# A change to a kernel

A Trainium2 kernel in raw Bass for eight cores. Each change is traced through the code before it is run; then its result is given, and at the end why.

## The inputs

The reference program's inputs, by name, type and shape, before any split over the cores:

~~~text
x: float32 [4, 256, 256]
ctx_1024: float32 [4, 256, 128]
L0_attn_Wqkv: float32 [768, 256]
L0_attn_WO: float32 [256, 256]
L0_xattn_Wq: float32 [128, 128]
L0_xattn_bq: float32 [128]
L0_xattn_Wk: float32 [128, 128]
L0_xattn_bk: float32 [128]
L0_ffn_weight: float32 [256, 256]
L0_ffn_bias: float32 [256]
L1_attn_Wq: float32 [2048, 256]
L1_attn_Wk: float32 [512, 256]
L1_attn_Wv: float32 [512, 256]
L1_attn_Wo: float32 [256, 2048]
L1_xattn_in_proj_w: float32 [256, 128]
L1_xattn_conv_w: float32 [256, 4]
L1_xattn_conv_b: float32 [256]
L1_xattn_x_proj_w: float32 [40, 256]
L1_xattn_dt_proj_w: float32 [256, 8]
L1_xattn_dt_proj_b: float32 [256]
L1_xattn_A_log: float32 [256, 16]
L1_xattn_D: float32 [256]
L1_ffn_input2: float32 [256, 256]
L1_ffn_scale: float32 []
L1_ffn_scale1: float32 []
~~~

## The kernel

This version passes the check below. Parts that the changes do not touch are left out, as marked.

~~~python
from contextlib import ExitStack
import numpy as np
import concourse.bass as bass
from concourse import mybir
P = 128
BATCH, T, D = 4, 256, 256
CORES = 8
TT = T // P
KD = D // P
C = 128
H = 16
DH0 = D // H
SPLIT = 4
PAIRS = H // 2
DH1, KVH = 128, 4
GROUP = H // KVH
DI, DS, DC, DR = 256, 16, 4, 8
EH = DI // P
SN = 4
GROUPS = DS // SN
UNITS = EH * GROUPS
ROW_B, ROW_C = 32, 64
ROWS = ROW_C + DS
LN_EPS, Q_EPS = 1e-5, 1e-8
ROUND = 1.5 * 2.0 ** 23
QB = 127.0
F8_MAX, F8_MIN_EXP = 448.0, 2.0 ** -6
F8_ROUND = 1.5 * 2.0 ** 20
F8_OVER = float(np.finfo(np.float32).max) / (F8_MAX + 16.0)
N_ROPE0 = TT * 2 * DH0
COLS = EH * (DC + DS + 3) + 2
AT_ROPE0, AT_IDENT = 0, N_ROPE0
EARLY = N_ROPE0 + P
AT_CAUSAL, AT_PICK, AT_HALF, AT_COLS = 0, P, P + TT * P, P + TT * P + TT
LATE = AT_COLS + COLS
ALU = mybir.AluOpType
ACT = mybir.ActivationFunctionType
F32, F32R, BF16, I32 = mybir.dt.float32, mybir.dt.float32r, mybir.dt.bfloat16, mybir.dt.int32
AX_X = mybir.AxisListType.X
LAG_T, LAG_V = 2, 3
WARM = {"loads": 6, "rope": 7, "drain": 2, "attn_out": 12, "quant": 28, "ffn": 20, "end": 15, "float8": 22}
HEAD_WARM = {1: 1, 2: 2, 3: 2, 4: 2, 5: 1, 6: 1, 7: 2, 8: 2, 9: 2, 10: 2, 11: 2, 12: 2, 13: 2, 14: 2, 15: 2, 16: 2, 17: 1}
AT0 = {"energy": 1, "ctx_max": 2, "ctx_exp": 3, "weights": 4, "ctx_norm": 5, "ctx_T": 6, "silu": 5, "ssm_x": 9, "ssm_dt": 11,
       "soft_in": 12, "float8": 16}
OUT_APART = [13, 15]
# ... lines 46 to 48 left out
    def __init__(self, ap, full, free, jobs):
        self.ap, self.full, self.free = ap, full, free
        self.names = [j if isinstance(j, str) else j[0] for j in jobs]
        self.drains = [1 if isinstance(j, str) else j[1] for j in jobs]
    def filled(self, job):
        return self.names.index(job) + 1
    def before(self, job):
        return sum(self.drains[:self.names.index(job)])
    def after(self, job):
        return sum(self.drains[:self.names.index(job) + 1])
class Steps:
    def __init__(self):
        self.n = 0
    def next(self):
        self.n += 1
        return self.n
def decoder_kernel(nc, dram, out):
    with ExitStack() as ctx:
        def sb(name, shape, dt=F32):
            return ctx.enter_context(nc.sbuf_tensor(name, shape, dt))
        def sem(name):
            return ctx.enter_context(nc.semaphore(name))
        def bank(name, jobs):
            ap = ctx.enter_context(nc.psum_tensor(name, [P, 512], F32))
            return Bank(ap, sem(name + "_full"), sem(name + "_free"), jobs)
# ... lines 74 to 79 left out
        half = late[:, AT_HALF:AT_COLS]
# ... lines 81 to 107 left out
        f1_scale = sb("f1_scale", [P, 2])
# ... lines 109 to 118 left out
        f1_out = sb("f1_out", [P, 4])
# ... lines 120 to 123 left out
        f8_x = turn[:, 0:3 * D].rearrange("p (c n) -> p c n", c=3)
# ... lines 125 to 166 left out
        probs1 = sb("probs1", [P, 3, TT, T])
        f8_w = probs1[:, :, :, :].rearrange("p c t n -> p c (t n)")
        conv_in = sb("conv_in", [P, EH, DC - 1 + T])
        conv = sb("conv", [P, EH, T])
        u = sb("u", [P, EH, T])
        x_dbl = sb("x_dbl", [ROWS, T])
        delta = sb("delta", [P, EH, T])
        du = sb("du", [P, EH, T])
        decay = sb("decay", [P, 2, SN, T])
        drive = sb("drive", [P, 2, SN, T])
        tap = sb("tap", [P, EH, T])
        y_part = sb("y_part", [P, 3, P])
        y_sum = sb("y_sum", [P, EH, P])
        y_half = sb("y_half", [P, EH, P])
        x4 = sb("x4", [P, TT, D])
        z, z_exp, z_sig, zy, gated, z_rows = (probs1[:, k // 2, k % 2, :].rearrange("p (e t) -> p e t", e=EH) for k in range(6))
        x5 = sb("x5", [P, D])
        xq1 = sb("xq1", [P, D], BF16)
        xq1T = sb("xq1T", [P, KD, P], BF16)
        x6 = sb("x6", [P, 1, D])
        resid = sb("resid", [P, TT, D])
        stats = sb("stats", [P, TT, 6])
        mean = sb("mean", [P, TT, 2])
        rstd = sb("rstd", [P, TT])
        root = sb("root", [P, 2, TT])
        guess = sb("guess", [P, 2, TT])
        heads0 = [[f"head{h}" for h in range(H) if h % 3 == r] for r in range(3)]
        heads1 = [[f"b_head{h}" for h in range(H) if h % 2 == r] for r in range(2)]
        work = [bank("work0", ["ctx_qk", "energy", "ctx_T", "ssm_x", "ssm_dt", ("attn_out", 0), ("ctx_out", 0),
                               "ffn", "q0", "k1", "q3", "q4", "q6"] + [f"out{h}" for h in OUT_APART] + ["ffn_c"]),
                bank("work1", ["q1", "q2", "k23", "q5", "q7", "end"])]
        sc = [bank("sc0", ["qk0"] + heads0[0] + [("attn_out", 0), ("ctx_out", 0), "ffn"] + heads1[0]),
              bank("sc1", ["qk1"] + heads0[1] + heads1[1]),
              bank("sc2", ["ssm_in", "qkT2", "qkT5"] + heads0[2] + [("wo", 0)])]
        tp = [bank("tp0", ["qkT0", "qkT3", "qkT6"] + [f"head{h}" for h in range(0, H, 2)] + ["attn_T", "x1_T", "xq_T", "x3_T", "v1_0"]
                   + [f"b_head{h}" for h in range(0, H, 2)] + [("gate_T", 0)]),
              bank("tp1", ["qkT1", "qkT4", "qkT7"] + [f"head{h}" for h in range(1, H, 2)] + ["attn_T", "x1_T", "tern_T", "xq_T", "x3_T", "v1_1"]
                   + [f"b_head{h}" for h in range(1, H, 2)] + ["xq_T_c"])]
        ov = bank("ov", ["v", ("attn", 0), "gamma", "k0"] + [f"out{h}" for h in range(H) if h not in OUT_APART])
        row_bank = [work[0], sc[0]]
        out_bank = [work[0] if h in OUT_APART else ov for h in range(H)]
        q_bank = [work[0] if f"q{p}" in work[0].names else work[1] for p in range(PAIRS)]
# ... lines 209 to 213 left out
        high0, rot0, split0, other_rows = sem("high0"), sem("rot0"), sem("split0"), sem("other_rows")
        max0, max1 = sem("max0"), sem("max1")
        xmax, xattn_ready = sem("xmax"), sem("xattn_ready")
        attn0_ready = sem("attn0_ready")
        x1_ready, x2_ready, xq0_ready, x3_ready, x4_ready = (sem(n) for n in ("x1_ready", "x2_ready", "xq0_ready", "x3_ready", "x4_ready"))
        tern_ready, a_exp, a_ready = sem("tern_ready"), sem("a_exp"), sem("a_ready")
        gamma_sums, gamma_ready, soft_added = sem("gamma_sums"), sem("gamma_ready"), sem("soft_added")
        inv1_ready, norm1 = sem("inv1_ready"), sem("norm1")
        var_ready, log_ready, guess_ready = sem("var_ready"), sem("log_ready"), sem("guess_ready")
        squares_ready = sem("squares_ready")
        time_scaled = sem("time_scaled")
        conv_ready, conv_exp, u_ready = sem("conv_ready"), sem("conv_exp"), sem("u_ready")
        soft_abs, soft_exp, soft_ln, du_ready = sem("soft_abs"), sem("soft_exp"), sem("soft_ln"), sem("du_ready")
        decay_ready, drive_ready, state_ready, state_used = (sem(n) for n in ("decay_ready", "drive_ready", "state_ready", "state_used"))
        y_summed = sem("y_summed")
        z_ready, z_exp_ready, gated_ready, x6_ready = (sem(n) for n in ("z_ready", "z_exp_ready", "gated_ready", "x6_ready"))
        xq1_ready, f1q_ready = sem("xq1_ready"), sem("f1q_ready")
        dve_step, pool_step = sem("dve_step"), sem("pool_step")
        scratch = nc.dram_tensor("rows_scratch", [2, DS * T], F32).ap()
        ROOTS = ["norm_1", "norm_2", "quant", "norm_3", "norm_4", "norm_5", "norm_6"]
        def nth_root(name):
            return ROOTS.index(name) + 1
        def flat(ap):
            return ap.rearrange("p t d -> p (t d)")
        block = ctx.enter_context(nc.Block())
        @block.sync
        def _(sp):
            def load(group, dst, src):
                sp.dma_start(dst, src).then_inc(s_w[group], 16)
            kp = "(k p) n -> p k n"
            for k in range(KD):
# ... lines 245 to 277 left out
            def mm(out_, lhsT, rhs, first, last):
                return pe.matmul(out_, lhsT, rhs, start=first, stop=last)
            def transposes(dst, blocks, idn):
                for k, blk in enumerate(blocks):
                    ins = pe.transpose(dst[:, k * P:(k + 1) * P], blk, idn)
                return ins
            def tiles_T(src):
                return [src[:, t, k * P:(k + 1) * P] for k in range(KD) for t in range(TT)]
            def wait_free(bk, job):
                if bk.before(job):
                    pe.wait_ge(bk.free, bk.before(job))
            def keep_warm(place):
                for _ in range(place if isinstance(place, int) else WARM[place]):
                    mm(work[1].ap[:, :], zeros[:, 0:P], zeros[:, :], True, True)
            def project_qk0(t):
                for k in range(KD):
                    pe.wait_ge(s_w[f"qk_{k}"], 32)
                    ins = mm(sc[t].ap[:, :], xT[:, k, t * P:(t + 1) * P], w_qk0[:, k, :], k == 0, k == KD - 1)
                ins.then_inc(sc[t].full, 1)
            def rows_out(bk, lhsT, rhs):
                for t in range(TT):
                    for k in range(KD):
                        ins = mm(bk.ap[:, t * D:(t + 1) * D], lhsT[:, k, t * P:(t + 1) * P], rhs[:, k, :],
                                 k == 0, k == KD - 1)
                return ins
            def ctx_qk():
                pe.wait_ge(s_w["ctx"], 32)
                for c in range(2):
                    ins = mm(work[0].ap[:, c * T:(c + 1) * T], w_ctx[:, c * C:(c + 1) * C], ctxT[:, :], True, True)
                ins.then_inc(work[0].full, 1)
            def ssm_in():
                for e in range(EH):
                    ins = mm(sc[2].ap[:, e * T:(e + 1) * T], w_ctx[:, 2 * C + e * P:2 * C + (e + 1) * P], ctxT[:, :], True, True)
                ins.then_inc(sc[2].full, 1)
            def energy():
                wait_free(work[0], "energy")
                for t in range(TT):
                    ins = mm(work[0].ap[:, t * T:(t + 1) * T], xqk[:, 0, t * P:(t + 1) * P], xqk[:, 1, :], True, True)
                ins.then_inc(work[0].full, 1)
            def ctx_T():
                pe.wait_ge(xattn_ready, 1)
                wait_free(work[0], "ctx_T")
                transposes(work[0].ap, tiles_T(xattn), ident).then_inc(work[0].full, 1)
            def ssm_x():
                pe.wait_ge(u_ready, 1)
                pe.wait_ge(s_w["ssm"], 32)
                wait_free(work[0], "ssm_x")
                for e in range(EH):
                    ins = mm(work[0].ap[0:ROWS, 0:T], w_x[:, e, :], u[:, e, :], e == 0, e == EH - 1)
                ins.then_inc(work[0].full, 1)
            def ssm_dt():
                wait_free(work[0], "ssm_dt")
                for e in range(EH):
                    ins = mm(work[0].ap[:, e * T:(e + 1) * T], w_dt[:, e * P:(e + 1) * P], x_dbl[0:DR, :], True, True)
                ins.then_inc(work[0].full, 1)
            def tern_T():
                pe.wait_ge(tern_ready, 1)
                wait_free(tp[1], "tern_T")
                for k in range(KD):
                    for n in range(KD):
                        ins = pe.transpose(tp[1].ap[:, 0:D].bitcast(BF16)[:, k * D + n * P:k * D + (n + 1) * P],
                                           w_tern[:, n, k * P:(k + 1) * P], ident_h[:, :])
                ins.then_inc(tp[1].full, 1)
            def gamma_rows():
                pe.wait_ge(tern_ready, 1)
                wait_free(ov, "gamma")
                for n in range(KD):
                    ins = mm(ov.ap[:, n * P:(n + 1) * P], ones[:, :], gdiag[:, n, :], True, True)
                ins.then_inc(ov.full, 1)
            def qk_transposes(p):
                bk = qkT_bank[p]
                wait_free(bk, f"qkT{p}")
                blocks = [qk_split[:, t, c, 2 * p:2 * p + 2, :, :].rearrange("p h s d -> p (h s d)")
                          for c in range(2) for t in range(TT)]
                transposes(bk.ap, blocks, ident).then_inc(bk.full, 1)
# ... lines 353 to 363 left out
            def probs_T_a(h):
                bk = tp[h % 2]
                pe.wait_ge(sc[h % 3].free, sc[h % 3].after(f"head{h}"))
                wait_free(bk, f"head{h}")
                transposes(bk.ap, [probs0[:, h % 3, k * P:(k + 1) * P] for k in range(3)], ident).then_inc(bk.full, 1)
# ... lines 369 to 380 left out
            def add_first(bk, job, src):
                wait_free(bk, job)
                mm(bk.ap[:, :], ident, flat(src[:, :, :]), True, False)
            def rows_first(job, src):
                for t, bk in enumerate(row_bank):
                    wait_free(bk, job)
                    mm(bk.ap[:, 0:D], ident, src[:, t, :], True, False)
            def rows_add(job, lhsT, rhs, alone=False):
                for t, bk in enumerate(row_bank):
                    for k in range(KD):
                        if t == 0:
                            wait_T(job, k)
                        ins = mm(bk.ap[:, 0:D], lhsT[:, k, t * P:(t + 1) * P], rhs[:, k, :], alone and k == 0, k == KD - 1)
                    ins.then_inc(bk.full, 1)
# ... lines 395 to 405 left out
            def wait_T(job, k):
                pe.wait_ge(tp[k].free, tp[k].after(job))
            def project_k(groups, bk, job):
                wait_free(bk, job)
                for j, g in enumerate(groups):
                    for k in range(KD):
                        if job == "k0":
                            wait_T("x3_T", k)
                        ins = mm(bk.ap[:, j * T:(j + 1) * T], w_k1[:, k, g * DH1:(g + 1) * DH1],
                                 x3T[:, k, :], k == 0, k == KD - 1)
                ins.then_inc(bk.full, 1)
            def project_v(t):
                wait_free(tp[t], f"v1_{t}")
                for k in range(KD):
                    ins = mm(tp[t].ap[:, :], x3T[:, k, t * P:(t + 1) * P], w_v1[:, k, :], k == 0, k == KD - 1)
                ins.then_inc(tp[t].full, 1)
            def project_q(p):
                bk = q_bank[p]
                wait_free(bk, f"q{p}")
                for j in range(2):
                    for k in range(KD):
                        ins = mm(bk.ap[:, j * T:(j + 1) * T], w_q1[:, k, (2 * p + j) * DH1:(2 * p + j + 1) * DH1],
                                 x3T[:, k, :], k == 0, k == KD - 1)
                ins.then_inc(bk.full, 1)
# ... lines 430 to 441 left out
            def probs_T_b(h):
                pe.wait_ge(norm1, h + 1)
                wait_free(tp[h % 2], f"b_head{h}")
                transposes(tp[h % 2].ap, [probs1[:, h % 3, t, k * P:(k + 1) * P] for k in range(TT) for t in range(TT)],
                           ident).then_inc(tp[h % 2].full, 1)
# ... lines 447 to 457 left out
            def attn_out_b(h):
                pe.wait_ge(out_bank[h].free, out_bank[h].after(f"out{h}"))
                for t in range(TT):
                    ins = mm(sc[2].ap[:, t * D:(t + 1) * D], attn1T[:, h, t * P:(t + 1) * P], w_o1[:, h, :], False,
                             h == H - 1 and t == TT - 1)
                if h == H - 1:
                    ins.then_inc(sc[2].full, 1)
# ... lines 465 to 569 left out
        def _(act):
            def copy(dst, src, scale=1.0):
                return nc.scalar.activation(dst, src, ACT.Copy, scale=scale)
            def drain(bk, job, dst, src=None):
                act.wait_ge(bk.full, bk.filled(job))
                copy(dst, bk.ap[:, :] if src is None else src).then_inc(bk.free, 1)
            def first_half(job, dst):
                drain(tp[0], job, dst[:, 0, :], tp[0].ap[:, 0:P].bitcast(BF16) if dst.dtype == BF16 else tp[0].ap[:, 0:T])
            def inverse_root(name, src, scale, bias, tiles=TT):
                n = nth_root(name)
                nc.scalar.activation(guess[:, 0, 0:tiles], src, ACT.Ln, scale=scale, bias=bias).then_inc(log_ready, 1)
                act.wait_ge(log_ready, n)
                nc.scalar.activation(guess[:, 1, 0:tiles], guess[:, 0, 0:tiles], ACT.Exp, scale=-0.5).then_inc(guess_ready, 1)
            def root_of_variance(name, tiles=TT):
                act.wait_ge(var_ready, sum(r != "quant" for r in ROOTS[:nth_root(name)]))
                inverse_root(name, mean[:, 0:tiles, 1], 1.0, eps[:, 0:1], tiles)
            def high_a(t):
                act.wait_ge(rot0, t + 1)
                rot = qk_rot[:, t, :].rearrange("p (c h d) -> p c h d", c=2, d=DH0)
                for c in range(2):
                    dst = qk_split[:, t, c, :, 0:2, :] if c == 0 else qk_split[:, t, c, :, 0:3:2, :]
                    src = rot[:, c, :, :].unsqueeze(2).to_broadcast([P, H, 2, DH0])
                    copy(dst.bitcast(F32R), src, DH0 ** -0.5 if c == 0 else 1.0).then_inc(high0, 1)
            def qkT_drain(p):
                bk, rows = qkT_bank[p], SPLIT * DH0
                act.wait_ge(bk.full, bk.filled(f"qkT{p}"))
                for r in range(2):
                    mine = slice(r * rows, (r + 1) * rows)
                    copy(qT0[mine, p, r, :], bk.ap[mine, 0:T])
                copy(kT0[:, p, :, :], bk.ap[:, T:2 * T].rearrange("p (t n) -> p t n", t=TT)).then_inc(bk.free, 1)
            def exp_a(h):
                act.wait_ge(max0, h + 1)
                bk = sc[h % 3]
                for t in range(TT):
                    cols_ = slice(t * P, t * P + (t + 1) * P)
                    ins = nc.scalar.activation(probs0[:, h % 3, cols_], bk.ap[:, cols_], ACT.Exp,
                                               bias=neg_max0[:, h, t:t + 1], accum_out=sums0[:, h, t:t + 1])
                ins.then_inc(bk.free, 1)
            def drain_a(h):
                drain(tp[h % 2], f"head{h}", probsT0[:, h % 3, :], tp[h % 2].ap[:, 0:3 * P])
            def weight_sums():
                act.wait_ge(s_w["ffn0"], 32)
                for n in range(KD):
                    ins = nc.scalar.activation(tern[:, n, :], w_f0[:, n, :], ACT.Abs, accum_out=gamma[:, n:n + 1])
                ins.then_inc(gamma_sums, 1)
            def ctx_bias():
                act.wait_ge(s_w["late"], 16)
                act.wait_ge(work[0].full, work[0].filled("ctx_qk"))
                for c in range(2):
                    ins = nc.scalar.activation(xqk[:, c, :], work[0].ap[:, c * T:(c + 1) * T], ACT.Identity, bias=b_x[:, c:c + 1])
                ins.then_inc(work[0].free, 1)
            def ctx_exp():
                act.wait_ge(xmax, 1)
                for t in range(TT):
                    ins = nc.scalar.activation(xattn[:, t, :], work[0].ap[:, t * T:(t + 1) * T], ACT.Exp,
                                               bias=xneg[:, t:t + 1], accum_out=xsum[:, t:t + 1])
                ins.then_inc(work[0].free, 1)
            def silu_exp(k):
                if k == 0:
                    act.wait_ge(conv_ready, 1)
                else:
                    act.wait_ge(conv_exp, k)
                dst, src = ((sig[:, 0, :, :], conv[:, :, :]), (sig[:, 1, :, :], sig[:, 0, :, :]), (sig[:, 0, :, :], sig[:, 1, :, :]))[k]
                nc.scalar.activation(dst, src, ACT.Ln if k == 1 else ACT.Exp, scale=1.0 if k == 1 else -1.0,
                                     bias=1.0 if k == 1 else 0.0).then_inc(conv_exp, 1)
            def softplus_in():
                act.wait_ge(work[0].full, work[0].filled("ssm_dt"))
                for e in range(EH):
                    ins = nc.scalar.activation(soft[:, 0, e, :], work[0].ap[:, e * T:(e + 1) * T], ACT.Identity, bias=b_dt[:, e:e + 1])
                ins.then_inc(work[0].free, 1)
            def softplus():
                act.wait_ge(soft_abs, 1)
                nc.scalar.activation(soft[:, 2, :, :], soft[:, 1, :, :], ACT.Exp, scale=-1.0).then_inc(soft_exp, 1)
                act.wait_ge(soft_exp, 1)
                nc.scalar.activation(soft[:, 3, :, :], soft[:, 2, :, :], ACT.Ln, bias=1.0).then_inc(soft_ln, 1)
            def decays(n):
                g, e = divmod(n, EH)
                if n == 0:
                    act.wait_ge(soft_added, 1)
                    act.wait_ge(a_ready, 1)
                if n >= 2:
                    act.wait_ge(state_ready, n - 1)
                for j in range(SN):
                    ins = nc.scalar.activation(decay[:, n % 2, j, 1:T], delta[:, e, 1:T], ACT.Exp,
                                               scale=a_neg[:, e, g * SN + j:g * SN + j + 1])
                ins.then_inc(decay_ready, 1)
            def exp_b(h):
                act.wait_ge(max1, h + 1)
                bk = sc[h % 2]
                if h >= 3:
                    act.wait_ge(tp[(h - 3) % 2].full, tp[(h - 3) % 2].filled(f"b_head{h - 3}"))
                for t in range(TT):
                    ins = nc.scalar.activation(probs1[:, h % 3, t, :], bk.ap[:, t * T:(t + 1) * T], ACT.Exp,
                                               bias=neg_max1[:, h, t:t + 1], accum_out=sums1[:, h, t:t + 1])
                ins.then_inc(bk.free, 1)
            def norm_b(h):
                act.wait_ge(inv1_ready, h + 1)
                for t in range(TT):
                    ins = copy(probs1[:, h % 3, t, :], probs1[:, h % 3, t, :], inv1[:, h, t:t + 1])
                ins.then_inc(norm1, 1)
            def drain_b(h):
                if h >= 2:
                    act.wait_ge(out_bank[h - 2].full, out_bank[h - 2].filled(f"out{h - 2}"))
                drain(tp[h % 2], f"b_head{h}", probsT1[:, h % 2, :, :].rearrange("p k t -> p (k t)"))
            def out_drain(h):
                drain(out_bank[h], f"out{h}", attn1T[:, h, :], out_bank[h].ap[:, 0:T])
# ... lines 676 to 679 left out
            act.wait_ge(sc[2].full, sc[2].filled("ssm_in"))
            copy(conv_in[:, :, DC - 1:], sc[2].ap[:, :].rearrange("p (e t) -> p e t", e=EH), half[:, 1:2]).then_inc(time_scaled, 1)
            drain(ov, "v", flat(v0[:, :, :]))
            ctx_bias()
            for p in range(0, 6, 2):
                qkT_drain(p)
            for s in range(H + LAG_T):
# ... lines 687 to 698 left out
                if s == AT0["weights"]:
                    weight_sums()
                    nc.scalar.activation(a_neg[:, :, :], a_log[:, :, :], ACT.Exp).then_inc(a_exp, 1)
            first_half("attn_T", attn0T)
            softplus()
# ... lines 704 to 717 left out
            decays(1)
            for s in range(H + LAG_V):
                if s < H:
                    exp_b(s)
                if s == 1:
                    for t in range(TT):
                        drain(tp[t], f"v1_{t}", v1[:, t, :])
                if 1 <= s <= H:
                    norm_b(s - 1)
                if 0 <= s - LAG_T < H:
                    drain_b(s - LAG_T)
                if 0 <= s - LAG_V:
                    out_drain(s - LAG_V)
                if s in DECAYS1:
                    decays(DECAYS1[s])
            root_of_variance("norm_4")
            act.wait_ge(z_ready, TT)
            nc.scalar.activation(z_exp[:, :, :], z[:, :, :], ACT.Exp, scale=-1.0).then_inc(z_exp_ready, 1)
            act.wait_ge(z_exp_ready, 1)
            nc.scalar.activation(z_sig[:, :, :], z_exp[:, :, :], ACT.Ln, bias=1.0).then_inc(z_exp_ready, 1)
            act.wait_ge(z_exp_ready, 2)
            nc.scalar.activation(z_exp[:, :, :], z_sig[:, :, :], ACT.Exp, scale=-1.0).then_inc(z_exp_ready, 1)
            root_of_variance("norm_5", 1)
            drain(tp[1], "xq_T_c", xq1T[:, :, :].rearrange("p k t -> p (k t)"), tp[1].ap[:, 0:P].bitcast(BF16))
            root_of_variance("norm_6", 1)
            act.wait_ge(x6_ready, 1)
            act.dma_start(out.rearrange("p (a f) -> p a f", a=1), x6[:, :, :]).then_inc(y_stored, 16)
            act.wait_ge(y_stored, 16)
        @block.vector
        def _(dve):
            steps, turns = Steps(), []
            v = nc.vector
            def second_half(job, dst):
                dve.wait_ge(tp[1].full, tp[1].filled(job))
                v.tensor_copy(dst[:, 1, :], tp[1].ap[:, 0:P].bitcast(BF16) if dst.dtype == BF16 else tp[1].ap[:, 0:T])\
                    .then_inc(tp[1].free, 1)
            def newton(name, dst, tiles=TT):
                a, g = root[:, 1, 0:tiles], guess[:, 1, 0:tiles]
                dve.wait_ge(guess_ready, nth_root(name))
                for t in range(tiles):
                    v.scalar_tensor_tensor(a[:, t:t + 1], g[:, t:t + 1], root[:, 0, t:t + 1], g[:, t:t + 1], ALU.mult, ALU.mult)\
                        .then_inc(dve_step, 1)
                    n = steps.next()
                dve.wait_ge(dve_step, n)
                v.scalar_tensor_tensor(dst, a, 1.5, g, ALU.add, ALU.mult).then_inc(dve_step, 1)
                dve.wait_ge(dve_step, steps.next())
            def norm(name, rows, dst, ready, filled=None, meanwhile=None):
                row_root(name, rows, filled, meanwhile)
                normalise(rows, dst, ready)
            def normalise(rows, dst, ready):
                for t, src in enumerate(rows):
                    v.tensor_scalar(dst[:, t, :], src, mean[:, t, 0:1], rstd[:, t:t + 1], ALU.subtract, ALU.mult).then_inc(ready, 1)
            def row_root(name, rows, filled=None, meanwhile=None):
                tiles = len(rows)
                for t, src in enumerate(rows):
                    if filled:
                        dve.wait_ge(*filled[t])
                    v.bn_stats(stats[:, t, :], src).then_inc(dve_step, 1)
                    dve.wait_ge(dve_step, steps.next())
                    ins = v.bn_aggr(mean[:, t, :], stats[:, t, :])
                    if t < tiles - 1:
                        ins.then_inc(dve_step, 1)
                        steps.next()
                ins.then_inc(var_ready, 1)
                dve.wait_ge(var_ready, sum(r != "quant" for r in ROOTS[:nth_root(name)]))
                v.tensor_scalar(root[:, 0, 0:tiles], mean[:, 0:tiles, 1], LN_EPS, -0.5, ALU.add, ALU.mult).then_inc(dve_step, 1)
                dve.wait_ge(dve_step, steps.next())
                if meanwhile:
                    meanwhile()
                newton(name, rstd[:, 0:tiles], tiles)
            def tiles_of(src):
                return [src[:, t, :] for t in range(src.shape[1])]
            def row_tiles(job):
                return [bk.ap[:, 0:D] for bk in row_bank], [(bk.full, bk.filled(job)) for bk in row_bank]
            def rows_of(bk):
                return bk.ap[:, :].rearrange("p (t d) -> p t d", t=TT)
            def rope_0(t):
# ... lines 795 to 811 left out
                dve.wait_ge(bk.free, bk.after(job))
                v.tensor_tensor(qk_rot[:, t, :], rope_a[:, t, 0, :], rope_a[:, t, 1, :], ALU.add).then_inc(rot0, 1)
            def low_0(t):
                rot = qk_rot[:, t, :].rearrange("p (c h d) -> p c h d", c=2, d=DH0)
# ... lines 816 to 847 left out
            def ctx_max():
                dve.wait_ge(work[0].full, work[0].filled("energy"))
                v.tensor_reduce(xneg[:, :], rows_of(work[0]), AX_X, ALU.max, negate=True).then_inc(xmax, 1)
            def ctx_norm():
                dve.wait_ge(work[0].free, work[0].after("energy"))
# ... lines 853 to 860 left out
            def own_time():
                dve.wait_ge(time_scaled, 1)
                late_half = conv_in[:, :, DC - 1 + P:]
                v.scalar_tensor_tensor(late_half, sc[2].ap[:, :].rearrange("p (e t) -> p e t", e=EH)[:, :, 0:P], half[:, 0:1],
                                       late_half, ALU.mult, ALU.add).then_inc(sc[2].free, 1)
            def softplus_abs():
                dve.wait_ge(work[0].free, work[0].after("ssm_dt"))
                v.tensor_scalar(flat(soft[:, 1, :, :]).bitcast(I32), flat(soft[:, 0, :, :]).bitcast(I32), 0x7FFFFFFF, None,
                                ALU.bitwise_and).then_inc(soft_abs, 1)
            def scan(n):
                dve.wait_ge(decay_ready, n + 1)
                dve.wait_ge(drive_ready, n + 1)
                v.tensor_tensor_scan(flat(drive[:, n % 2, :, :]), flat(decay[:, n % 2, :, :]),
                                     flat(drive[:, n % 2, :, :]), 0.0, ALU.mult, ALU.add).then_inc(state_ready, 1)
            def skip_y():
                dve.wait_ge(y_summed, 1)
                for e in range(EH):
                    ins = v.scalar_tensor_tensor(y_half[:, e, :], u[:, e, P:], d_skip[:, e:e + 1], y_sum[:, e, :],
                                                 ALU.mult, ALU.add)
                    if e == 0:
                        ins.then_inc(dve_step, 1)
                        steps.next()
                return ins
            def own_rows():
                own_half(z_rows, rows_of(sc[2])).then_inc(dve_step, 1)
                dve.wait_ge(dve_step, steps.next())
            def own_half(dst, src):
                v.tensor_scalar(dst[:, :, :], src[:, :, 0:P], half[:, 0:1], None, ALU.mult).then_inc(dve_step, 1)
                dve.wait_ge(dve_step, steps.next())
                return v.scalar_tensor_tensor(dst[:, :, :], src[:, :, P:2 * P], half[:, 1:2], dst[:, :, :], ALU.mult, ALU.add)
            def quant_0():
                dve.wait_ge(x2_ready, TT)
                v.tensor_reduce(f0[:, 1, :], x2[:, :, :], AX_X, ALU.max, apply_absolute_value=True).then_inc(dve_step, 1)
                steps.next()
                dve.wait_ge(squares_ready, 1)
                v.tensor_scalar(root[:, 0, :], f0[:, 0, :], -0.5 / D, -0.5 * Q_EPS, ALU.mult, ALU.add).then_inc(dve_step, 1)
                dve.wait_ge(dve_step, steps.next())
                newton("quant", f0[:, 4, :])
                v.tensor_tensor(f0[:, 5, :], f0[:, 1, :], f0[:, 4, :], ALU.mult).then_inc(dve_step, 1)
                dve.wait_ge(dve_step, steps.next())
                v.tensor_scalar(f0[:, 7, :], f0[:, 5, :], 1.0 / QB, Q_EPS, ALU.mult, ALU.add).then_inc(dve_step, 1)
                k = steps.next()
                v.tensor_scalar(f0[:, 6, :], f0[:, 5, :], 1.0 / QB, None, ALU.mult).then_inc(dve_step, 1)
                steps.next()
                dve.wait_ge(dve_step, k)
                v.reciprocal(f0[:, 3, :], f0[:, 7, :]).then_inc(dve_step, 1)
                dve.wait_ge(dve_step, steps.next())
                for t in range(TT):
                    v.tensor_scalar(xn0[:, t, :], x2[:, t, :], f0[:, 4, t:t + 1], f0[:, 3, t:t + 1],
                                    ALU.mult, ALU.mult).then_inc(dve_step, 1)
                    steps.next()
                scaled = steps.n
                for t in range(TT):
                    dve.wait_ge(dve_step, scaled - TT + 1 + t)
                    v.tensor_scalar(xr0[:, t, :], xn0[:, t, :], ROUND, ROUND, ALU.add, ALU.subtract).then_inc(dve_step, 1)
                    steps.next()
                rounded = steps.n
                for t in range(TT):
                    dve.wait_ge(dve_step, rounded - TT + 1 + t)
                    v.tensor_scalar(xq0[:, t, :], xr0[:, t, :], QB, -QB, ALU.min, ALU.max).then_inc(xq0_ready, 1)
            def gamma_drain():
                drain(ov, "gamma", gamma_row[:, :], ov.ap[:, 0:D])
            def residual_3():
                for t, bk in enumerate(row_bank):
                    dve.wait_ge(bk.full, bk.filled("ffn"))
                    v.tensor_tensor(xn0[:, t, :], bk.ap[:, 0:D], gamma_row[:, :], ALU.mult).then_inc(bk.free, 1)
                for t, bk in enumerate(row_bank):
                    dve.wait_ge(bk.free, bk.after("ffn"))
                    v.scalar_tensor_tensor(resid[:, t, :], xn0[:, t, :], f0[:, 6, t:t + 1], x2b[:, t, :],
                                           ALU.mult, ALU.add).then_inc(dve_step, 1)
                    n = steps.next()
                dve.wait_ge(dve_step, n)
            def weight_scales():
                dve.wait_ge(gamma_sums, 1)
                v.tensor_scalar(gamma[:, 0:KD], gamma[:, 0:KD], 1.0 / D, None, ALU.mult).then_inc(dve_step, 1)
                dve.wait_ge(dve_step, steps.next())
                v.tensor_scalar(gamma[:, KD:], gamma[:, 0:KD], Q_EPS, None, ALU.add).then_inc(dve_step, 1)
                dve.wait_ge(dve_step, steps.next())
                v.reciprocal(gamma[:, KD:], gamma[:, KD:]).then_inc(gamma_ready, 1)
            def drain(bk, job, dst, src):
                dve.wait_ge(bk.full, bk.filled(job))
                v.tensor_copy(dst, src).then_inc(bk.free, 1)
            def qkT_drain(p):
                bk, rows = qkT_bank[p], SPLIT * DH0
                dve.wait_ge(bk.full, bk.filled(f"qkT{p}"))
                for r in range(2):
                    mine = slice(r * rows, (r + 1) * rows)
                    v.tensor_copy(qT0[mine, p, r, :], bk.ap[mine, 0:T]).then_inc(dve_step, 1)
                    steps.next()
                v.tensor_copy(kT0[:, p, :, :], bk.ap[:, T:2 * T].rearrange("p (t n) -> p t n", t=TT)).then_inc(bk.free, 1)
            def float8(dst, src, scale, tmp, done, steps_from=0, steps_to=7, parts=1):
                width = src.shape[1] // parts
                for k in range(steps_from, steps_to):
                    for c in range(parts):
                        cut = slice(c * width, (c + 1) * width)
                        t0, t1, t2 = (tmp[:, j, cut] for j in range(3))
                        if k:
                            dve.wait_ge(dve_step, steps.n - (parts - 1 if k < 6 else parts - 1 - c))
                        if k == 0:
                            ins = v.tensor_scalar(t0, src[:, cut], scale, None, ALU.mult)
                        elif k == 1:
                            ins = v.tensor_scalar(t1.bitcast(I32), t0.bitcast(I32), 0x7F800000, None, ALU.bitwise_and)
                        elif k == 2:
                            ins = v.tensor_scalar(t2, t1, F8_MIN_EXP, F8_ROUND, ALU.max, ALU.mult)
                        elif k == 3:
                            ins = v.tensor_tensor(t1, t0, t2, ALU.add)
                        elif k == 4:
                            ins = v.tensor_tensor(t0, t1, t2, ALU.subtract)
                        elif k == 5:
                            ins = v.tensor_scalar(t1, t0, F8_OVER, 0.0, ALU.mult, ALU.mult)
                        else:
                            ins = v.tensor_tensor(dst[:, cut], t0, t1, ALU.add)
                        if k < 6:
                            ins.then_inc(dve_step, 1)
                            steps.next()
                        else:
                            ins.then_inc(done, 1)
            def float8_weights(steps_from, steps_to):
                float8(flat(w_f1q[:, :, :]), flat(w_f1[:, :, :]), f1_scale[:, 1:2], f8_w, f1q_ready, steps_from, steps_to)
            def float8_scales():
                dve.wait_ge(s_w["ffn1"], 48)
                v.reciprocal(f1_out[:, 0:2], f1_scale[:, :]).then_inc(dve_step, 1)
                dve.wait_ge(dve_step, steps.next())
                v.tensor_tensor(f1_out[:, 2:3], f1_out[:, 0:1], f1_out[:, 1:2], ALU.mult).then_inc(dve_step, 1)
                steps.next()
            def rope_bank(bk, job, n, tab, dst):
                dve.wait_ge(bk.full, bk.filled(job))
                if turns:
                    dve.wait_ge(*turns[-1])
                lower = DH1 // 2
                src = bk.ap[:, 0:n * T].rearrange("p (j t) -> p j t", j=n)
                crossed = rope_b[:, 0:n * T].rearrange("p (j t) -> p j t", j=n)
                def table(c, rows):
                    return rope1[rows, c, :].unsqueeze(1).to_broadcast([rows.stop - rows.start, n, T])
                for lo in (0, lower):
                    rows, other = slice(lo, lo + lower), slice(lower - lo, P - lo)
                    v.tensor_tensor(crossed[rows], src[other], table(tab + 1, rows), ALU.mult).then_inc(dve_step, 1)
                    k = steps.next()
                dve.wait_ge(dve_step, k)
                v.tensor_tensor(src, src, table(tab, slice(0, P)), ALU.mult).then_inc(dve_step, 1)
                dve.wait_ge(dve_step, steps.next())
                v.tensor_tensor(dst, src, crossed, ALU.add).then_inc(bk.free, 1)
                turns.append((bk.free, bk.after(job)))
            def rope_k(groups):
                bk, job = k_bank[groups[0]]
                rope_bank(bk, job, len(groups), 2, kT1[:, groups[0]:groups[-1] + 1, :])
            def rope_q(p):
                if p >= 2:
                    h = 2 * (p - 2) + 1
                    dve.wait_ge(sc[h % 2].full, sc[h % 2].filled(f"b_head{h}"))
                rope_bank(q_bank[p], f"q{p}", 2, 0, qT1[:, p % 2, :, :])
            def max_b(h):
                bk = sc[h % 2]
                dve.wait_ge(bk.full, bk.filled(f"b_head{h}"))
                v.tensor_reduce(neg_max1[:, h, :], rows_of(bk), AX_X, ALU.max, negate=True).then_inc(max1, 1)
            def inverse_b(h):
                dve.wait_ge(sc[h % 2].free, sc[h % 2].after(f"b_head{h}"))
                v.reciprocal(inv1[:, h, :], sums1[:, h, :]).then_inc(inv1_ready, 1)
# ... lines 1019 to 1072 left out
            quant_0()
            v.tensor_tensor(x2b[:, :, :], x2[:, :, :], f0_bias[:, :].unsqueeze(1).to_broadcast([P, TT, D]), ALU.add).then_inc(dve_step, 1)
            x2b_step = steps.next()
            second_half("xq_T", xq0T)
# ... lines 1077 to 1088 left out
                if s < H:
                    max_b(s)
                if s >= 1:
                    inverse_b(s - 1)
                if s == 1:
                    rope_k([1])
                if s == 5:
                    rope_k([2, 3])
                if s % 2 == 0 and 2 <= s and s // 2 + 1 < PAIRS:
                    rope_q(s // 2 + 1)
                if s in SCANS1:
                    scan(SCANS1[s])
            skip_y().then_inc(dve_step, 1)
            y_step = steps.next()
            dve.wait_ge(sc[2].full, sc[2].filled("wo"))
            row_root("norm_4", tiles_of(rows_of(sc[2])), meanwhile=own_rows)
            normalise(tiles_of(z_rows), z, z_ready)
            normalise(tiles_of(rows_of(sc[2])), x4, x4_ready)
            dve.wait_ge(z_ready, TT)
            dve.wait_ge(dve_step, y_step)
            v.tensor_tensor(zy[:, :, :], z[:, :, :], y_half[:, :, :], ALU.mult).then_inc(dve_step, 1)
            dve.wait_ge(dve_step, steps.next())
            dve.wait_ge(z_exp_ready, 3)
            v.tensor_tensor(flat(gated[:, :, :]), flat(zy[:, :, :]), flat(z_exp[:, :, :]), ALU.mult).then_inc(gated_ready, 1)
            dve.wait_ge(tp[0].full, tp[0].filled("gate_T"))
            norm("norm_5", [tp[0].ap[:, 0:D]], x5[:, :].unsqueeze(1), dve_step)
            dve.wait_ge(dve_step, steps.next())
            float8(xq1[:, :], x5[:, :], f1_scale[:, 0:1], f8_x, xq1_ready, parts=KD)
            dve.wait_ge(work[0].full, work[0].filled("ffn_c"))
            v.scalar_tensor_tensor(resid[:, 0, :], work[0].ap[:, 0:D], f1_out[:, 2:3], x5[:, :], ALU.mult, ALU.add).then_inc(dve_step, 1)
            dve.wait_ge(dve_step, steps.next())
            norm("norm_6", [resid[:, 0, :]], x6, x6_ready)
        @block.gpsimd
        def _(pool):
            steps = Steps()
            g = nc.gpsimd
            def low_keys():
                pool.wait_ge(high0, 2)
                for s in range(2):
                    ins = g.tensor_tensor(qk_split[:, 0, 1, :, 2 * s + 1, :].bitcast(F32R),
                                          qk_rot[:, 0, D:].rearrange("p (h d) -> p h d", d=DH0),
                                          qk_split[:, 0, 1, :, 0, :], ALU.subtract)
                    if s == 0:
                        ins.then_inc(pool_step, 1)
                        steps.next()
                ins.then_inc(split0, 1)
            def conv_0():
                pool.wait_ge(s_w["late"], 16)
                pool.wait_ge(sc[2].free, sc[2].after("ssm_in"))
                for j in range(DC):
                    for e in range(EH):
                        src = conv_in[:, e, j:j + T]
                        if j == 0:
                            g.tensor_scalar(conv[:, e, :], src, w_conv[:, e, 0:1], b_conv[:, e:e + 1], ALU.mult, ALU.add).then_inc(pool_step, 1)
                        else:
                            g.tensor_scalar(tap[:, e, :], src, w_conv[:, e, j:j + 1], None, ALU.mult).then_inc(pool_step, 1)
                        n = steps.next()
                    if j:
# ... lines 1147 to 1153 left out
            def silu_u():
                pool.wait_ge(conv_exp, 3)
                g.tensor_tensor(flat(u[:, :, :]), flat(conv[:, :, :]), flat(sig[:, 0, :, :]), ALU.mult).then_inc(u_ready, 1)
            def ternary():
                pool.wait_ge(gamma_ready, 1)
                for n in range(KD):
                    g.tensor_scalar(tern[:, n, :], w_f0[:, n, :], gamma[:, KD + n:KD + n + 1], None, ALU.mult).then_inc(pool_step, 1)
                    steps.next()
                    g.tensor_scalar(gdiag[:, n, :], ident, gamma[:, n:n + 1], None, ALU.mult).then_inc(pool_step, 1)
                    k = steps.next()
                pool.wait_ge(pool_step, k)
                g.tensor_scalar(flat(tern[:, :, :]), flat(tern[:, :, :]), ROUND, ROUND, ALU.add, ALU.subtract).then_inc(pool_step, 1)
                pool.wait_ge(pool_step, steps.next())
                g.tensor_scalar(flat(w_tern[:, :, :]), flat(tern[:, :, :]), 1.0, -1.0, ALU.min, ALU.max).then_inc(tern_ready, 1)
                pool.wait_ge(a_exp, 1)
                g.tensor_scalar(flat(a_neg[:, :, :]), flat(a_neg[:, :, :]), -1.0, None, ALU.mult).then_inc(a_ready, 1)
            def softplus_sum():
                x_, e_rest, e_, ln_ = (flat(soft[:, k, :, :]) for k in range(4))
                pool.wait_ge(soft_exp, 1)
                g.tensor_scalar(e_rest, e_, 1.0, 1.0, ALU.add, ALU.subtract).then_inc(pool_step, 1)
                pool.wait_ge(pool_step, steps.next())
                pool.wait_ge(soft_ln, 1)
                g.tensor_tensor(e_rest, e_, e_rest, ALU.subtract).then_inc(pool_step, 1)
                pool.wait_ge(pool_step, steps.next())
                g.tensor_tensor(e_rest, ln_, e_rest, ALU.add).then_inc(pool_step, 1)
                steps.next()
                g.tensor_scalar(e_, x_, 0.0, None, ALU.max).then_inc(pool_step, 1)
                pool.wait_ge(pool_step, steps.next())
                g.tensor_tensor(flat(delta[:, :, :]), e_, e_rest, ALU.add).then_inc(soft_added, 1)
                g.tensor_scalar(tap[:, :, 0:P], u[:, :, 0:P], half[:, 1:2], None, ALU.mult).then_inc(pool_step, 1)
                n = steps.next()
                pool.wait_ge(soft_added, 1)
# ... lines 1186 to 1198 left out
            def read_out(n):
# ... lines 1200 to 1203 left out
                pool.wait_ge(pool_step, steps.next())
                g.tensor_tensor(y_part[:, 0:2, :], st[:, 0:2, :], st[:, 2:4, :], ALU.add).then_inc(state_used, 1)
                pool.wait_ge(state_used, n + 1)
                dst = y_sum[:, e, :] if k == 0 else y_part[:, 2, :]
# ... lines 1208 to 1240 left out
    scale = np.float32(DH1 ** -0.5)
# ... lines 1242 to 1245 left out
def kernel(**inputs):
# ... lines 1247 to 1251 left out
    rows = np.concatenate([np.arange(DR), np.arange(ROW_B, ROW_B + DS), np.arange(ROW_C, ROW_C + DS)])
# ... lines 1253 to 1269 left out
    for core in range(CORES):
# ... lines 1271 to 1277 left out
    dram = {n[3:]: nc.dram_tensor(n, a.shape, _mybir.dt.from_np(a.dtype), kind="ExternalInput").ap() for n, a in feeds[0].items()}
    out = nc.dram_tensor("out_0", (P, D), F32, kind="ExternalOutput").ap()
# ... lines 1280 to 1283 left out
~~~

## The check

Each version is built for the chip and then run in the instruction-level simulator with its race detector on. The run must end, and the outputs must be finite and agree with the reference within bounds. A version can fail by a data race, a semaphore race, a deadlock, NaN or inf, wrong values, a read of memory that it has not written, or a refusal by the build. The simulator fills memory that was never written with NaN and refuses most reads of bytes that still belong to an earlier tile.

## Change 1, to the kernel above

~~~diff
--- before.py
+++ after.py
@@ -179,7 +179,7 @@
         y_sum = sb("y_sum", [P, EH, P])
         y_half = sb("y_half", [P, EH, P])
         x4 = sb("x4", [P, TT, D])
-        z, z_exp, z_sig, zy, gated, z_rows = (probs1[:, k // 2, k % 2, :].rearrange("p (e t) -> p e t", e=EH) for k in range(6))
+        z_other, z_exp, z_sig, zy, gated, z_rows = (probs1[:, k // 2, k % 2, :].rearrange("p (e t) -> p e t", e=EH) for k in range(6))
         x5 = sb("x5", [P, D])
         xq1 = sb("xq1", [P, D], BF16)
         xq1T = sb("xq1T", [P, KD, P], BF16)
@@ -190,6 +190,8 @@
         rstd = sb("rstd", [P, TT])
         root = sb("root", [P, 2, TT])
         guess = sb("guess", [P, 2, TT])
+        neg_rstd = sb("neg_rstd", [P, TT])
+        over = sb("over", [P, 3])
         heads0 = [[f"head{h}" for h in range(H) if h % 3 == r] for r in range(3)]
         heads1 = [[f"b_head{h}" for h in range(H) if h % 2 == r] for r in range(2)]
         work = [bank("work0", ["ctx_qk", "energy", "ctx_T", "ssm_x", "ssm_dt", ("attn_out", 0), ("ctx_out", 0),
@@ -226,7 +228,8 @@
         soft_abs, soft_exp, soft_ln, du_ready = sem("soft_abs"), sem("soft_exp"), sem("soft_ln"), sem("du_ready")
         decay_ready, drive_ready, state_ready, state_used = (sem(n) for n in ("decay_ready", "drive_ready", "state_ready", "state_used"))
         y_summed = sem("y_summed")
-        z_ready, z_exp_ready, gated_ready, x6_ready = (sem(n) for n in ("z_ready", "z_exp_ready", "gated_ready", "x6_ready"))
+        z_halves, neg_rstd_ready, z_exp_ready, gated_ready, x6_ready = (
+            sem(n) for n in ("z_halves", "neg_rstd_ready", "z_exp_ready", "gated_ready", "x6_ready"))
         xq1_ready, f1q_ready = sem("xq1_ready"), sem("f1q_ready")
         dve_step, pool_step = sem("dve_step"), sem("pool_step")
         scratch = nc.dram_tensor("rows_scratch", [2, DS * T], F32).ap()
@@ -730,9 +733,15 @@
                     out_drain(s - LAG_V)
                 if s in DECAYS1:
                     decays(DECAYS1[s])
+            act.wait_ge(sc[2].full, sc[2].filled("wo"))
+            for k, dst in enumerate((z_rows, z_other)):
+                copy(dst[:, :, :], sc[2].ap[:, :].rearrange("p (e t) -> p e t", e=EH)[:, :, k * P:(k + 1) * P],
+                     half[:, k:k + 1]).then_inc(z_halves, 1)
             root_of_variance("norm_4")
-            act.wait_ge(z_ready, TT)
-            nc.scalar.activation(z_exp[:, :, :], z[:, :, :], ACT.Exp, scale=-1.0).then_inc(z_exp_ready, 1)
+            act.wait_ge(neg_rstd_ready, 1)
+            for e in range(EH):
+                ins = nc.scalar.activation(z_exp[:, e, :], z_rows[:, e, :], ACT.Exp, scale=neg_rstd[:, e:e + 1])
+            ins.then_inc(z_exp_ready, 1)
             act.wait_ge(z_exp_ready, 1)
             nc.scalar.activation(z_sig[:, :, :], z_exp[:, :, :], ACT.Ln, bias=1.0).then_inc(z_exp_ready, 1)
             act.wait_ge(z_exp_ready, 2)
@@ -881,13 +890,25 @@
                         ins.then_inc(dve_step, 1)
                         steps.next()
                 return ins
-            def own_rows():
-                own_half(z_rows, rows_of(sc[2])).then_inc(dve_step, 1)
-                dve.wait_ge(dve_step, steps.next())
-            def own_half(dst, src):
-                v.tensor_scalar(dst[:, :, :], src[:, :, 0:P], half[:, 0:1], None, ALU.mult).then_inc(dve_step, 1)
-                dve.wait_ge(dve_step, steps.next())
-                return v.scalar_tensor_tensor(dst[:, :, :], src[:, :, P:2 * P], half[:, 1:2], dst[:, :, :], ALU.mult, ALU.add)
+            def own_centered():
+                dve.wait_ge(z_halves, 2)
+                for e in range(EH):
+                    v.scalar_tensor_tensor(z_rows[:, e, :], z_rows[:, e, :], mean[:, e, 0:1], z_other[:, e, :],
+                                           ALU.subtract, ALU.add).then_inc(dve_step, 1)
+                    steps.next()
+            def gate(y_step):
+                rows = tiles_of(rows_of(sc[2]))
+                row_root("norm_4", rows, meanwhile=own_centered)
+                v.tensor_scalar(neg_rstd[:, :], rstd[:, :], -1.0, None, ALU.mult).then_inc(neg_rstd_ready, 1)
+                normalise(rows, x4, x4_ready)
+                dve.wait_ge(dve_step, y_step)
+                for e in range(EH):
+                    v.scalar_tensor_tensor(zy[:, e, :], z_rows[:, e, :], rstd[:, e:e + 1], y_half[:, e, :],
+                                           ALU.mult, ALU.mult).then_inc(dve_step, 1)
+                    steps.next()
+                dve.wait_ge(dve_step, steps.n)
+                dve.wait_ge(z_exp_ready, 3)
+                v.tensor_tensor(flat(gated[:, :, :]), flat(zy[:, :, :]), flat(z_exp[:, :, :]), ALU.mult).then_inc(gated_ready, 1)
             def quant_0():
                 dve.wait_ge(x2_ready, TT)
                 v.tensor_reduce(f0[:, 1, :], x2[:, :, :], AX_X, ALU.max, apply_absolute_value=True).then_inc(dve_step, 1)
@@ -975,6 +996,37 @@
                             steps.next()
                         else:
                             ins.then_inc(done, 1)
+            def float8_rows(dst, src, scale, tmp, ready):
+                width = src.shape[1] // KD
+                for k in range(5):
+                    for c in range(KD):
+                        cut = slice(c * width, (c + 1) * width)
+                        t0, t1, t2 = (tmp[:, j, cut] for j in range(3))
+                        if k:
+                            dve.wait_ge(dve_step, steps.n - (KD - 1 if k < 4 else KD - 1 - c))
+                        if k == 0:
+                            ins = v.tensor_scalar(t0, src[:, cut], scale, None, ALU.mult)
+                        elif k == 1:
+                            ins = v.tensor_scalar(t1.bitcast(I32), t0.bitcast(I32), 0x7F800000, None, ALU.bitwise_and)
+                        elif k == 2:
+                            ins = v.tensor_scalar(t2, t1, F8_MIN_EXP, F8_ROUND, ALU.max, ALU.mult)
+                        elif k == 3:
+                            ins = v.tensor_tensor(t1, t0, t2, ALU.add)
+                        else:
+                            ins = v.tensor_tensor(dst[:, cut], t1, t2, ALU.subtract)
+                        if k < 4:
+                            ins.then_inc(dve_step, 1)
+                            steps.next()
+                        else:
+                            ins.then_inc(ready, 1)
+            def float8_overflow(rows, ready):
+                dve.wait_ge(ready, KD)
+                v.tensor_reduce(over[:, 0:1], rows, AX_X, ALU.max, apply_absolute_value=True).then_inc(dve_step, 1)
+                dve.wait_ge(dve_step, steps.next())
+                v.tensor_scalar(over[:, 1:2], over[:, 0:1], F8_OVER, 0.0, ALU.mult, ALU.mult).then_inc(dve_step, 1)
+                dve.wait_ge(dve_step, steps.next())
+                v.tensor_tensor(over[:, 2:3], over[:, 1:2], f1_out[:, 2:3], ALU.add).then_inc(dve_step, 1)
+                dve.wait_ge(dve_step, steps.next())
             def float8_weights(steps_from, steps_to):
                 float8(flat(w_f1q[:, :, :]), flat(w_f1[:, :, :]), f1_scale[:, 1:2], f8_w, f1q_ready, steps_from, steps_to)
             def float8_scales():
@@ -1101,21 +1153,14 @@
             skip_y().then_inc(dve_step, 1)
             y_step = steps.next()
             dve.wait_ge(sc[2].full, sc[2].filled("wo"))
-            row_root("norm_4", tiles_of(rows_of(sc[2])), meanwhile=own_rows)
-            normalise(tiles_of(z_rows), z, z_ready)
-            normalise(tiles_of(rows_of(sc[2])), x4, x4_ready)
-            dve.wait_ge(z_ready, TT)
-            dve.wait_ge(dve_step, y_step)
-            v.tensor_tensor(zy[:, :, :], z[:, :, :], y_half[:, :, :], ALU.mult).then_inc(dve_step, 1)
-            dve.wait_ge(dve_step, steps.next())
-            dve.wait_ge(z_exp_ready, 3)
-            v.tensor_tensor(flat(gated[:, :, :]), flat(zy[:, :, :]), flat(z_exp[:, :, :]), ALU.mult).then_inc(gated_ready, 1)
+            gate(y_step)
             dve.wait_ge(tp[0].full, tp[0].filled("gate_T"))
             norm("norm_5", [tp[0].ap[:, 0:D]], x5[:, :].unsqueeze(1), dve_step)
             dve.wait_ge(dve_step, steps.next())
-            float8(xq1[:, :], x5[:, :], f1_scale[:, 0:1], f8_x, xq1_ready, parts=KD)
+            float8_rows(xq1[:, :], x5[:, :], f1_scale[:, 0:1], f8_x, xq1_ready)
+            float8_overflow(xq1[:, :], xq1_ready)
             dve.wait_ge(work[0].full, work[0].filled("ffn_c"))
-            v.scalar_tensor_tensor(resid[:, 0, :], work[0].ap[:, 0:D], f1_out[:, 2:3], x5[:, :], ALU.mult, ALU.add).then_inc(dve_step, 1)
+            v.scalar_tensor_tensor(resid[:, 0, :], work[0].ap[:, 0:D], over[:, 2:3], x5[:, :], ALU.mult, ALU.add).then_inc(dve_step, 1)
             dve.wait_ge(dve_step, steps.next())
             norm("norm_6", [resid[:, 0, :]], x6, x6_ready)
         @block.gpsimd
~~~

### Trace

1. The diff, hunk by hunk.
- `z` becomes `z_other`, the same bytes `probs1[:, 0, 0, :]`; `z_rows` stays at `probs1[:, 2, 1, :]`.
- New SBUF: `neg_rstd` [P,2] and `over` [P,3], 20 payload bytes per partition.
- `z_ready` goes; `z_halves` and `neg_rstd_ready` come.
- ScalarE: waits for `sc[2].full` "wo", makes two scaled copies from bank sc2 into `z_rows` and `z_other`, then `root_of_variance("norm_4")`, then two Exps with `scale=neg_rstd`.
- VectorE: `own_rows` and `own_half` are replaced by `own_centered` and `gate`.
- VectorE: `float8_rows` and `float8_overflow` are added.
- The tail calls `gate(y_step)`, and the last residual takes `over[:, 2:3]`.

2. Shapes and arithmetic of the gate. The view `"p (e t) -> p e t"` of 512 columns gives [P,2,256]. Trip k=0 reads columns 0:128 and 256:384; trip k=1 reads 128:256 and 384:512. Each destination is [P,2,128]. `own_centered` computes `(z_rows - mean) + z_other`, the selected half less its row mean. `zy = z_rows * rstd * y_half` and `z_exp = exp(-rstd * z_rows)` equal the old expressions in the normalised `z`, apart from rounding.

3. Do the ScalarE writes to `z_rows` and `z_other` overtake readers of the old `probs1`? Slot 0 last held head 15, slot 2 head 14. `probs_T_b(h)` transposes them on PE, and PE raises `sc[2].full` at `attn_out_b(15)`. The TensorE page of the Trainium skill states that matmuls complete in program order, so the readers are finished. The same chain follows ScalarE's own `norm_b(15)` write. Closed.

4. Is `z_rows` ready for each reader? The copies raise `z_halves` to 1, then 2; `dve.wait_ge(z_halves, 2)` stands before the subtraction. `mean` is covered by the `var_ready` wait in `row_root`. The two subtractions take steps n+1 and n+2; `newton` then waits on later `dve_step` values, which include both. `neg_rstd` is issued after `newton`'s final wait, and its completion raises `neg_rstd_ready` to 1. ScalarE therefore sees finished `z_rows` and `neg_rstd`.

5. Can this cross-wait hang? PE's "wo" needs `out_drain(15)`, which ScalarE issues at s=18, before its new wait on `sc[2].full`. VectorE publishes `var_ready` before waiting for `z_halves`; ScalarE publishes `z_halves` before waiting for `var_ready`. Then guess, `newton`, `neg_rstd_ready`, Exp, `z_exp_ready` follow in one direction. No cycle appears.

6. What orders ScalarE against VectorE on bank sc2? ScalarE executes `act.wait_ge(sc[2].full, sc[2].filled("wo"))` and at once reads all 128 partitions of sc2. VectorE executes `dve.wait_ge(sc[2].full, sc[2].filled("wo"))`, and `row_root` issues `v.bn_stats(stats[:, t, :], src)` with `src` in sc2, columns 0:256 and then 256:512. Both engines are released by the same PE increment.

7. Is there a later edge that separates these reads? VectorE first waits on `z_halves` inside `meanwhile`, after both `bn_stats` and the `root` operation. ScalarE first waits on `var_ready` after both copies. So neither pair of reads is ordered, and nothing stops copy k=0 running while tile 0 is in `bn_stats`. VectorE may arrive late because of scans or `skip_y`, but no semaphore makes it late. The old code read sc2 in this phase from VectorE alone.

8. Does read against read matter? The Trainium skill's PSUM page says any two of the engines on one bank and one 32-partition quadrant collide, ScalarE reads with VectorE reads included, whatever the columns, and that the readers may get wrong data. All four quadrants of sc2 are shared here. This is an unordered bank conflict. Whether the simulator's detector reports two reads cannot be seen in the code. The later `normalise(rows, x4, x4_ready)` reads of sc2 come after `z_halves` reached 2, so they are ordered.

9. `float8_rows` counts, relative to entry. k=0 makes steps 1 and 2. At k=1, c=0 the wait is 2-1=1; at c=1 it is 3-1=2. At k=3 the waits are 5 and 6, making steps 7 and 8. At k=4, c=0 waits for 7 and c=1 for 8. Each wait names the same column part's previous stage. The final subtraction writes `dst` and raises `xq1_ready` to 2 in all, the old total.

10. Overflow. `float8_overflow` waits for `xq1_ready` at 2, reduces the bf16 row into fp32 and multiplies by `F8_OVER`, then 0.0: zero for |value| up to 448, NaN from 480 on. Adding `f1_out[:, 2:3]` leaves the scale unchanged in the normal case. Values with four significant bits are exact in bf16. `f1_out` came earlier on VectorE, and many later `dve_step` waits have covered its step. Each `over` column is waited on before its reader. No wrong number or uninitialised read follows.

11. Reuse of `rstd` by norm_5: its reader `neg_rstd` is finished once ScalarE's chain gives `z_exp_ready` 3, which VectorE awaits, and its other readers, the `x4` normalise and `zy`, by the `dve_step` wait after `zy`. Operands are legal: the new `scalar_tensor_tensor` calls use SBUF tensors, and the final one has only `work[0]` in PSUM. Twenty payload bytes and one net semaphore are small growth.

12. Weighing. Data flow, counts and rounding hold. The one finding is the ScalarE copies of sc2 against VectorE's `bn_stats` on the same bank, released together and joined only afterwards. The forecast is a PSUM bank conflict reported as a data race, with real doubt because both accesses are reads.

Verdict before the run: it fails with a data race (chance of passing: 43 in 100).

### Result

The version failed with a data race.

~~~text
PsumBankConflict: PSUM bank conflict (core 0): Activation READ(sc2) and the earlier DVE READ(sc2) both use PSUM bank 4, partitions 0-31, and nothing orders them: the earlier instruction is DVE instruction #240 and engine Activation is only synchronized with DVE instructions through #237.
Prior Instruction I-1871 : DVE BNStats wait:S[sc2_full]>=9 out=[dt.float32@stats_set:[[12, 128], [1, 6]]] in=[dt.float32@sc2_set:[[512, 128], [1, 256]]]  update:S[dve_step]++1
Current Instruction I-1394 : ACT Activation wait:S[sc2_full]>=9 out=[dt.float32@probs1_set+1280:[[1536, 128], [1, 256]]] in=[dt.float32@sc2_set:[[512, 128], [256, 2], [1, 128]], 0, dt.float32@late_set+384:[[434, 128], [1, 1]], 0] func=ActivationFunctionType.Copy  update:S[z_halves]++1
~~~

## Trying a fix

Steps 6 and 7 found it: ACT I-1394, copy k=0 into z_rows (probs1_set+1280), against DVE I-1871, tile 0's bn_stats, both released by sc2_full>=9 on bank 4. The repair is to order both copies after both bn_stats; var_ready already signals that.

~~~diff
--- before.py
+++ after.py
@@ -734,9 +734,9 @@
                 if s in DECAYS1:
                     decays(DECAYS1[s])
+            root_of_variance("norm_4")
             act.wait_ge(sc[2].full, sc[2].filled("wo"))
             for k, dst in enumerate((z_rows, z_other)):
                 copy(dst[:, :, :], sc[2].ap[:, :].rearrange("p (e t) -> p e t", e=EH)[:, :, k * P:(k + 1) * P],
                      half[:, k:k + 1]).then_inc(z_halves, 1)
-            root_of_variance("norm_4")
             act.wait_ge(neg_rstd_ready, 1)
             for e in range(EH):
~~~

The var_ready wait now precedes both copies, and VectorE waits for each bn_stats before its bn_aggr. The x4 reads still follow z_halves at 2. VectorE raises var_ready before waiting for z_halves, and ScalarE's Ln and Exp need nothing later, so no cycle forms. No count or space changes. The remaining risk is a later fault in the gate or the float8 tail that the first report hid; it looks small. Chance of passing: 90 in 100.

The patched version passed the check.

The run confirms that waiting for `var_ready` before the copies removes the reported conflict and lets the check end with right values; the patched version was not run on a chip. The patch cures the fault and keeps the ScalarE copies. It gives up their overlap with `bn_stats`, and they now also queue behind ScalarE's Ln and Exp. Waiting for `var_ready` directly before the copies, with Ln and Exp after them, would make the same order; that version was not run.

## Why change 1 failed

The deciding rule is on the Trainium skill's PSUM page and in the message: two engines on one bank and quadrant need an order, even when both only read. Before the change VectorE alone read the bank in this phase, so its own queue kept the reads apart.

A chip would be harmed whenever the reads overlap: that page records a collision error and mostly wrong data for ScalarE reads against VectorE reads. Not run on a chip here.

The trace in hindsight. The forecast was right. Steps 6 and 7 decided it, with step 8 supplying the read-against-read rule. The result settles step 8's open doubt: the detector does report two reads. The pass of the patched version bears out steps 9 and 10 as far as this check reaches. Step 10's "`f1_out` came earlier on VectorE" rests on a left-out line, since the call of `float8_scales` is not printed.

To carry over. When a change gives a second engine a PSUM bank to read after the same full-semaphore as another engine's reads, look for an edge between those two reads, because ScalarE against VectorE on one bank and quadrant conflicts even when neither writes.
